# A change to a kernel

A Trainium2 kernel in Tile for eight cores. Each change is traced through the code before it is run; then its result is given, and at the end why.

## The inputs

From the reference program:

~~~python
kernel_name = 'mk_cond_resid_d4_seqx_r4_cc8392'
~~~

The reference program's inputs, by name, type and shape, before any split over the cores:

~~~text
x: bfloat16 [2, 1024, 256]
cond_8: bfloat16 [2, 8]
L0_cond_W_base: bfloat16 [256, 256]
L0_cond_b_base: bfloat16 [256]
L0_cond_As: bfloat16 [8, 16, 256]
L0_cond_Bs: bfloat16 [8, 256, 16]
L1_cond_weight: bfloat16 [8, 256, 256]
L1_cond_mask: bfloat16 [256, 256]
L1_cond_bias: bfloat16 [256]
L2_cond_skill_gate: bfloat16 [8, 256, 1024]
L2_cond_skill_up: bfloat16 [8, 256, 1024]
L2_cond_skill_down: bfloat16 [8, 1024, 256]
L2_cond_shared_gate: bfloat16 [256, 1024]
L2_cond_shared_up: bfloat16 [256, 1024]
L2_cond_shared_down: bfloat16 [1024, 256]
L3_cond_W_up: bfloat16 [8, 512, 256]
L3_cond_b_up: bfloat16 [8, 512]
L3_cond_W_gate: bfloat16 [8, 512, 256]
L3_cond_b_gate: bfloat16 [8, 512]
L3_cond_W_down: bfloat16 [8, 256, 512]
L3_cond_b_down: bfloat16 [8, 256]
~~~

## The kernel

This version passes the check below.

~~~python
import concourse.bass as bass
import concourse.tile as tile
from concourse import mybir
from concourse.libnrt import (
    PhysicalAddress,
    get_dma_mask_from_physical,
    logical_to_physical_core_id,
)
BF = mybir.dt.bfloat16
F32 = mybir.dt.float32
U32 = mybir.dt.uint32
ACT = mybir.ActivationFunctionType
OP = mybir.AluOpType
ET = mybir.EngineType
def input_shard_spec():
    return {
        "x": ("core_a", ("core_b", "hbm"), None),
        "cond_8": ("core_a", None),
        "L1_cond_weight": (None, ("core_b", "hbm"), None),
        "L1_cond_mask": (("core_b", "hbm"), None),
    }
CHUNKS = ((0, 128), (128, 64), (192, 64))
def kernel(tc, ins, outs):
    nc = tc.nc
    out = outs[0]
    with (
        tc.sbuf_pool(name="sb", bufs=1) as sb,
        tc.sbuf_pool(name="wk", bufs=3) as wk,
        tc.psum_pool(name="ps", bufs=7) as ps,
        tc.psum_pool(name="pacc", bufs=1) as pacc,
        tc.manual_schedule(engines={ET.PE, ET.Activation, ET.DVE, ET.SP, ET.Pool}),
    ):
        def T(shape, dt, name):
            return sb.tile(shape, dt, name=name)
        def P(name, dt=F32):
            n = 512 if dt == F32 else 1024
            return ps.tile([128, n], dt, name=name, tag="ps")
        mm = lambda o, l, r, start, stop: nc.tensor.matmul(o, lhsT=l, rhs=r, start=start, stop=stop, skip_group_check=True)
        lw = T([128, 4, 256], BF, "lw")
        nc.sync.dma_start(lw[:], ins["L1_cond_weight"].rearrange("(gp g2) o t -> (g2 o) gp t", g2=2))
        condb = T([128, 8], BF, "condb")
        nc.sync.dma_start(condb[:], ins["cond_8"][0, :].partition_broadcast(128))
        ident = T([128, 128], BF, "ident")
        nc.gpsimd.memset(ident[:], 1.0)
        mk = T([64, 256], BF, "mk")
        nc.gpsimd.dma_start(mk[:], ins["L1_cond_mask"][:, :])
        nc.gpsimd.affine_select(
            out=ident[:], in_=ident[:], pattern=[[-1, 128]], compare_op=OP.is_equal, fill=0.0, base=0, channel_multiplier=1
        )
        xs = T([128, 2, 256], BF, "xs")
        nc.gpsimd.dma_start(xs[:], ins["x"][0].rearrange("(t p) c -> p t c", p=128))
        bs = T([128, 2, 8, 16], BF, "bs")
        for k in range(2):
            nc.sync.dma_start(bs[:, k], ins["L0_cond_Bs"][:, k * 128 : (k + 1) * 128, :].rearrange("e p r -> p e r"))
        As = T([128, 256], BF, "As")
        nc.sync.dma_start(As[:], ins["L0_cond_As"].rearrange("e r c -> (e r) c"))
        wb = T([128, 2, 256], BF, "wb")
        nc.sync.dma_start(wb[:], ins["L0_cond_W_base"].rearrange("(k p) c -> p k c", p=128))
        ones = T([128, 512], BF, "ones")
        nc.vector.memset(ones[:], 1.0)
        def bias_row(nm, n, eng):
            t = T([128, n], BF, nm)
            eng.memset(t[:], 0.0)
            return t
        b0 = bias_row("b0", 256, nc.vector)
        nc.sync.dma_start(b0[0:1, :], ins["L0_cond_b_base"][:].unsqueeze(0))
        b1 = bias_row("b1", 256, nc.vector)
        nc.sync.dma_start(b1[0:1, :], ins["L1_cond_bias"][:].unsqueeze(0))
        eblk = T([128, 8], BF, "eblk")
        nc.gpsimd.memset(eblk[:], 2.0)
        for cm, b, st in ((1, 0, -16), (-1, 15, 16)):
            nc.gpsimd.affine_select(
                out=eblk[:], in_=eblk[:], pattern=[[st, 8]], compare_op=OP.is_ge, fill=0.0, base=b, channel_multiplier=cm
            )
        def spin(n, cols=512):
            d = P("spin")
            for _ in range(n):
                mm(d[:, 0:cols], ones[:, 0:128], ones[:, 0:cols], True, True)
        warm = T([1, 1], F32, "warm")
        nc.scalar.activation(warm[:], ones[0:1, 0:1], ACT.Gelu_apprx_tanh)
        istk = T([128, 64], BF, "istk")
        nc.vector.tensor_tensor(istk[:], ident[:, 0:64], ident[:, 64:128], OP.add)
        cstk = T([128, 4], BF, "cstk")
        for h in range(2):
            nc.vector.tensor_copy(
                cstk[h * 64 : (h + 1) * 64, :], condb[h * 64 : (h + 1) * 64, :].rearrange("p (g h) -> p h g", h=2)[:, h, :]
            )
        diag = T([128, 4, 64], BF, "diag")
        nc.vector.tensor_tensor(
            diag[:],
            istk[:].unsqueeze(1).broadcast_to([128, 4, 64]),
            cstk[:].unsqueeze(2).broadcast_to([128, 4, 64]),
            OP.mult,
        )
        spin(5)
        pm = P("pm", BF)
        for t in range(2):
            nc.tensor.transpose(pm[:, t * 64 : (t + 1) * 64], mk[:, t * 128 : (t + 1) * 128], ident[0:64, 0:64])
        mkT = T([128, 128], BF, "mkT")
        nc.scalar.copy(mkT[:], pm[:, 0:128])
        spin(1, 384)
        pwb = P("pwb")
        for gp in range(4):
            for t in range(2):
                mm(pwb[:, t * 64 : (t + 1) * 64], lw[:, gp, t * 128 : (t + 1) * 128], diag[:, gp, :], gp == 0 and t == 0, gp == 3)
        mine = T([128, 64, 2], BF, "mine")
        wq = T([128, 256, 2], BF, "wq")
        mx = T([128, 8], BF, "mx")
        idx = T([128, 8], U32, "idx")
        dlt = T([128, 1], F32, "dlt")
        th = T([128, 1], F32, "th")
        e8 = T([128, 8], F32, "e8")
        condr = T([128, 1], F32, "condr")
        Asx = T([128, 256], BF, "Asx")
        bsT = T([128, 256], BF, "bsT")
        nc.vector.max(mx[:], condb[:])
        nc.vector.max_index(idx[:], mx[:], condb[:])
        nc.vector.tensor_tensor(dlt[:], mx[:, 0:1], mx[:, 1:2], OP.subtract)
        nc.vector.tensor_tensor(e8[:], condb[:], eblk[:], OP.mult)
        nc.vector.tensor_reduce(condr[:], e8[:], axis=mybir.AxisListType.X, op=OP.add)
        nc.vector.tensor_scalar(Asx[:], As[:], condr[:, 0:1], None, OP.mult)
        nc.vector.tensor_tensor(
            mine[:].rearrange("p o t -> p t o"),
            pwb[:, 0:128].rearrange("p (t o) -> p t o", t=2),
            mkT[:].rearrange("p (t o) -> p t o", t=2),
            OP.mult,
        )
        nc.scalar.activation(th[:], dlt[:], ACT.Tanh, scale=0.5)
        def chip(arm):
            return arm.logical % 128 - arm.logical % 8, arm.logical % 8, arm.node_id_4 & 1
        def target(arm, base, rank, node):
            pd = logical_to_physical_core_id(base + rank, node, trn_type="TRN2")
            pa = PhysicalAddress.from_phys(pd)
            return dict(pid=pa.pnc, routing_id=pa.rid, dma_engine_mask=get_dma_mask_from_physical(arm.pa.phys, pd))
        with tc.collective(replica_groups=[list(range(8))], shared_outs=[wq[:]], sems=1, alternate_barrier_sems=True) as cx:
            for arm in tc.SwitchCoreId([ET.Pool], n=256):
                base, r, node = chip(arm)
                for d in range(1, 4):
                    cx.remote_dma(wq[:, (r % 4) * 64 : (r % 4 + 1) * 64, :], mine[:], remote_sem=cx.sems[0], **target(arm, base, (r & 4) + ((r + d) & 3), node))
                nc.gpsimd.tensor_copy(wq[:, (r % 4) * 64 : (r % 4 + 1) * 64, :], mine[:])
                cx.wait_inc(cx.sems[0], 48, acquire=[wq[:]])
        gw, uw, dw = [], [], []
        for e in range(3):
            gw.append(T([128, 2, 1024], BF, f"gw{e}"))
            uw.append(T([128, 2, 1024], BF, f"uw{e}"))
            dw.append(T([128, 8, 256], BF, f"dw{e}"))
        def load_gu(w_t, src, c0, c1):
            nc.sync.dma_start(w_t[:, :, c0:c1], src.rearrange("(k p) i -> p k i", p=128)[:, :, c0:c1])
        def load_d(e, d_s, k0, k1):
            nc.sync.dma_start(dw[e][:, k0:k1], d_s.rearrange("(k p) h -> p k h", p=128)[:, k0:k1])
        def pick(c):
            return nc.sync.value_load(idx[0:1, c : c + 1], min_val=0, max_val=7)
        load_gu(gw[0], ins["L2_cond_shared_gate"], 0, 512)
        r0 = pick(0)
        load_gu(uw[0], ins["L2_cond_shared_up"], 0, 512)
        load_d(0, ins["L2_cond_shared_down"], 0, 4)
        load_gu(gw[0], ins["L2_cond_shared_gate"], 512, 1024)
        load_gu(uw[0], ins["L2_cond_shared_up"], 512, 1024)
        load_d(0, ins["L2_cond_shared_down"], 4, 8)
        r1 = pick(1)
        for e, r in ((1, r0), (2, r1)):
            load_gu(gw[e], ins["L2_cond_skill_gate"][bass.ds(r, 1), :, :].rearrange("o h i -> (o h) i"), 0, 1024)
            load_gu(uw[e], ins["L2_cond_skill_up"][bass.ds(r, 1), :, :].rearrange("o h i -> (o h) i"), 0, 1024)
            load_d(e, ins["L2_cond_skill_down"][bass.ds(r, 1), :, :].rearrange("o i h -> (o i) h"), 0, 8)
        wuT = T([128, 2, 512], BF, "wuT")
        wgT = T([128, 2, 512], BF, "wgT")
        wdT = T([128, 4, 256], BF, "wdT")
        nc.sync.dma_start_transpose(wuT[:], ins["L3_cond_W_up"][bass.ds(r0, 1), :, :].rearrange("o h d -> (o h) d"))
        nc.sync.dma_start_transpose(wgT[:], ins["L3_cond_W_gate"][bass.ds(r0, 1), :, :].rearrange("o h d -> (o h) d"))
        nc.sync.dma_start_transpose(wdT[:], ins["L3_cond_W_down"][bass.ds(r0, 1), :, :].rearrange("o d h -> (o d) h"))
        bias = {}
        bcol = {}
        for nm, src, n in (("bu", "L3_cond_b_up", 512), ("bg", "L3_cond_b_gate", 512), ("bd", "L3_cond_b_down", 256)):
            bias[nm] = bias_row(nm, n, nc.gpsimd)
            nc.sync.dma_start(bias[nm][0:1, :], ins[src][bass.ds(r0, 1), :])
            bcol[nm] = T([128, n // 128], BF, nm + "c")
            nc.sync.dma_start(
                bcol[nm][:], ins[src][bass.ds(r0, 1), :].rearrange("o (c p) -> p (o c)", p=128), allow_slow_non_contiguous=True
            )
        buh = T([128, 4], F32, "buh")
        pb = P("pb", BF)
        for k in range(2):
            nc.tensor.transpose(pb[:, k * 128 : (k + 1) * 128], bs[:, k].rearrange("p e r -> p (e r)"), ident[:])
        nc.vector.tensor_copy(bsT[:], pb[:, 0:256])
        xT = T([128, 2, 256], BF, "xT")
        pt = P("pt", BF)
        for c in range(2):
            for t in range(2):
                nc.tensor.transpose(pt[:, c * 256 + t * 128 : c * 256 + (t + 1) * 128], xs[:, t, c * 128 : (c + 1) * 128], ident[:])
        nc.scalar.copy(xT[:].rearrange("p c t -> p (c t)"), pt[:, 0:512])
        wgt = T([128, 2], F32, "wgt")
        nc.vector.tensor_scalar(wgt[:, 0:1], th[:], 0.5, 0.5, OP.mult, OP.add)
        nc.vector.tensor_scalar(wgt[:, 1:2], th[:], -0.5, 0.5, OP.mult, OP.add)
        weT = T([128, 2, 256], BF, "weT")
        for c in range(2):
            pw = P("pw")
            for k in range(2):
                mm(pw[:, k * 128 : (k + 1) * 128], wb[:, k, c * 128 : (c + 1) * 128], ident[:], k == 0, False)
            mm(pw[:, 0:256], Asx[:, c * 128 : (c + 1) * 128], bsT[:], False, True)
            nc.vector.tensor_copy(weT[:, c, 0:128], pw[:, 0:128])
            nc.scalar.copy(weT[:, c, 128:256], pw[:, 128:256])
        def resid(dst, w_t, src, bias):
            pp = [[P("px") for _ in range(2)] for _ in range(2)]
            for h in range(2):
                for oc in range(2):
                    mm(pp[h][oc][:, 0:128], bias[:, oc * 128 : (oc + 1) * 128], ones[:, 0:128], True, False)
            for h in range(2):
                tk = slice(h * 128, (h + 1) * 128)
                for oc in range(2):
                    p = pp[h][oc][:, 0:128]
                    mm(p, ident[:], src[:, oc, tk], False, False)
                    for c in range(2):
                        mm(p, w_t(c, oc), src[:, c, tk], False, c == 1)
                    (nc.scalar.copy if oc else nc.vector.tensor_copy)(dst[:, oc, tk], p)
        x1 = T([128, 2, 256], BF, "x1")
        resid(x1, lambda c, oc: weT[:, c, oc * 128 : (oc + 1) * 128], xT, b0)
        x2 = T([128, 2, 256], BF, "x2")
        resid(x2, lambda t, oc: wq[:, oc * 128 : (oc + 1) * 128, t], x1, b1)
        acc = pacc.tile([128, 2, 256], F32, name="acc")
        seen = []
        def gate_up(e, c0, n, ibs):
            return gu_act(e, c0, n, ibs, *gu_mm(e, c0, n, ibs))
        def gu_mm(e, c0, n, ibs):
            pg = P("pg")
            pu = P("pu")
            for w_t, p_t in ((gw[e], pg), (uw[e], pu)):
                for j, ib in enumerate(ibs):
                    for hc in range(2):
                        mm(
                            p_t[:, j * n : (j + 1) * n],
                            w_t[:, hc, ib * 128 : (ib + 1) * 128],
                            x2[:, hc, c0 : c0 + n],
                            j == 0 and hc == 0,
                            hc == 1,
                        )
            return pg, pu
        def gu_halves(e, c0, n, ibs):
            pg = P("pg")
            pu = P("pu")
            m = n // 2
            for h in range(2):
                for w_t, p_t in ((gw[e], pg), (uw[e], pu)):
                    for j, ib in enumerate(ibs):
                        for hc in range(2):
                            mm(
                                p_t[:, j * n + h * m : j * n + (h + 1) * m],
                                w_t[:, hc, ib * 128 : (ib + 1) * 128],
                                x2[:, hc, c0 + h * m : c0 + (h + 1) * m],
                                h == 0 and j == 0 and hc == 0,
                                hc == 1,
                            )
            return pg, pu
        def gu_act(e, c0, n, ibs, pg, pu):
            m = n * len(ibs)
            gl = wk.tile([128, 512], BF, name="gl")
            nc.scalar.activation(gl[:, 0:m], pg[:, 0:m], ACT.Gelu_apprx_tanh)
            hid = wk.tile([128, 512], BF, name="hid")
            if e == 0:
                nc.vector.tensor_tensor(hid[:, 0:m], pu[:, 0:m], gl[:, 0:m], OP.mult)
            else:
                nc.vector.scalar_tensor_tensor(hid[:, 0:m], pu[:, 0:m], wgt[:, e - 1 : e], gl[:, 0:m], OP.mult, OP.mult)
            return hid
        def down(e, c0, n, ibs, hid):
            for j, ib in enumerate(ibs):
                for dc in range(2):
                    mm(
                        acc[:, dc, c0 : c0 + n],
                        dw[e][:, ib, dc * 128 : (dc + 1) * 128],
                        hid[:, j * n : (j + 1) * n],
                        not seen,
                        e == 2 and ib == 7,
                    )
                    seen.append(1)
        x3 = T([128, 2, 256], BF, "x3")
        res = [T([n, 256], BF, f"res{i}") for i, (_, n) in enumerate(CHUNKS)]
        def resid3(c0, n):
            nc.vector.tensor_tensor(x3[:, :, c0 : c0 + n], acc[:, :, c0 : c0 + n], x2[:, :, c0 : c0 + n], OP.add)
        us, tt, q, h3 = {}, {}, {}, {}
        for i, (_, n) in enumerate(CHUNKS):
            us[i] = T([128, 4, n], F32, f"us{i}")
            tt[i] = T([128, 4, n], BF, f"tt{i}")
            q[i] = T([128, 4, n], BF, f"q{i}")
            h3[i] = T([128, 4, n], BF, f"h3{i}")
        def proj0(i, w_t):
            c0, n = CHUNKS[i]
            p = P("p3")
            for hb in range(4):
                for dc in range(2):
                    mm(
                        p[:, hb * n : (hb + 1) * n],
                        w_t[:, dc, hb * 128 : (hb + 1) * 128],
                        x3[:, dc, c0 : c0 + n],
                        hb == 0 and dc == 0,
                        dc == 1,
                    )
            return p[:, 0 : 4 * n].rearrange("p (h n) -> p h n", h=4)
        def use_up(i, p):
            for hb in range(4):
                nc.scalar.activation(us[i][:, hb], p[:, hb], ACT.Identity, bias=buh[:, hb : hb + 1], scale=0.5)
            nc.scalar.activation(tt[i][:], us[i][:], ACT.Tanh)
        def use_gate(i, p):
            for hb in range(4):
                nc.vector.scalar_tensor_tensor(q[i][:, hb], p[:, hb], bcol["bg"][:, hb : hb + 1], us[i][:, hb], OP.add, OP.mult)
        def swish(i, hs):
            for sl in hs:
                nc.vector.scalar_tensor_tensor(h3[i][:, sl], tt[i][:, sl], 1.0, q[i][:, sl], OP.add, OP.mult)
        NC = CHUNKS[2][1]
        def bias2():
            pp = []
            for row in ("bu", "bg"):
                p = P("p3")
                for hb in range(4):
                    mm(p[:, hb * NC : (hb + 1) * NC], bias[row][:, hb * 128 : (hb + 1) * 128], ones[:, 0:NC], hb == 0, False)
                pp.append(p)
            return pp
        def proj2(i, pp):
            c0 = CHUNKS[i][0]
            for w_t, p in zip((wuT, wgT), pp):
                for hb in range(4):
                    for dc in range(2):
                        mm(
                            p[:, hb * NC : (hb + 1) * NC],
                            w_t[:, dc, hb * 128 : (hb + 1) * 128],
                            x3[:, dc, c0 : c0 + NC],
                            False,
                            dc == 1,
                        )
        def us_tt(i, pp, hs):
            pu = pp[0][:, 0 : 4 * NC].rearrange("p (h n) -> p h n", h=4)
            for sl in hs:
                nc.scalar.mul(us[i][:, sl], pu[:, sl], 0.5)
            for sl in hs:
                nc.scalar.activation(tt[i][:, sl], pu[:, sl], ACT.Tanh, scale=0.5)
        def q_(i, pp, hs):
            pg = pp[1][:, 0 : 4 * NC].rearrange("p (h n) -> p h n", h=4)
            for sl in hs:
                nc.vector.tensor_tensor(q[i][:, sl], pg[:, sl], us[i][:, sl], OP.mult)
        def final_pre(i, split):
            c0, n = CHUNKS[i]
            pos = [P("po") for _ in range(split)]
            w = 256 // split
            for k, po in enumerate(pos):
                mm(po[0:n, 0:w], ones[:, 0:n], bias["bd"][:, k * w : (k + 1) * w], True, False)
                for m in range(w // 128):
                    dc = k * (w // 128) + m
                    src = x3[:, dc, c0 : c0 + n]
                    mm(po[0:n, m * 128 : (m + 1) * 128], src, ident[:], False, False)
            return pos
        def final(i, pos):
            c0, n = CHUNKS[i]
            w = 256 // len(pos)
            order = [(hb, k) for hb in range(2) for k in range(len(pos))] + [(hb, k) for k in range(len(pos)) for hb in (2, 3)]
            for hb, k in order:
                h = h3[i][:, hb, :]
                mm(pos[k][0:n, 0:w], h, wdT[:, hb, k * w : (k + 1) * w], False, hb == 3)
            for k, po in enumerate(pos):
                ev = nc.vector.tensor_copy if i == 2 and k == 0 else nc.scalar.copy
                ev(res[i][:, k * w : (k + 1) * w], po[0:n, 0:w])
        A, B, C = CHUNKS
        steps = [(0, 0, 256, (2 * k, 2 * k + 1)) for k in range(4)]
        lo, hi, al = range(4), range(4, 8), range(8)
        steps += [(1, *A, lo), (1, *A, hi), (1, *B, al), (2, *A, lo), (2, *A, hi), (2, *B, al)]
        pend = []
        for k, s in enumerate(steps):
            hid = gu_act(*s, *(gu_mm if k else gu_halves)(*s))
            pend.append((*s, hid))
            while len(pend) > (2 if k < 3 else 1):
                down(*pend.pop(0))
        last = pend.pop()
        resid3(*A)
        nc.vector.tensor_scalar(buh[:], bcol["bu"][:], 0.5, None, OP.mult)
        s1, s2 = (1, *C, al), (2, *C, al)
        h1 = gate_up(*s1)
        use_up(0, proj0(0, wuT))
        pg0 = proj0(0, wgT)
        down(*last)
        use_gate(0, pg0)
        resid3(*B)
        swish(0, (slice(0, 2), slice(2, 4)))
        h2 = gate_up(*s2)
        use_up(1, proj0(1, wuT))
        use_gate(1, proj0(1, wgT))
        swish(1, (slice(0, 4),))
        down(*s1, h1)
        final(0, final_pre(0, 1))
        down(*s2, h2)
        resid3(*C)
        ppc = bias2()
        proj2(2, ppc)
        halves = (slice(0, 2), slice(2, 4))
        us_tt(2, ppc, halves)
        q_(2, ppc, halves)
        swish(2, halves)
        final(1, final_pre(1, 1))
        final(2, final_pre(2, 2))
        gat = [T([n, 8, 256], BF, f"gat{i}") for i, (_, n) in enumerate(CHUNKS)]
        out_v = out.rearrange("b (s q) d -> q (b s) d", q=256)
        with tc.collective(
            replica_groups=[list(range(8))], shared_outs=[g[:] for g in gat], sems=3, alternate_barrier_sems=True
        ) as cc:
            for arm in tc.SwitchCoreId([ET.Pool, ET.SP], n=256):
                base, r, node = chip(arm)
                if r:
                    for i in range(3):
                        cc.remote_dma(gat[i][:, r, :], res[i][:], remote_sem=cc.sems[i], **target(arm, base, 0, node))
                else:
                    cc.wait_entry_barrier(synchronizes=[g[:] for g in gat])
                    for i, (c0, n) in enumerate(CHUNKS):
                        nc.gpsimd.tensor_copy(gat[i][:, 0, :], res[i][:])
                        cc.wait_inc(cc.sems[i], 3 * 16 + 4 * 8, acquire=[gat[i][:]])
                        nc.sync.dma_start(out_v[c0 : c0 + n], gat[i][:])
~~~

## The check

Each version is built for the chip and then run in the instruction-level simulator with its race detector on. The run must end, and the outputs must be finite and agree with the reference within bounds. A version can fail by a data race, a semaphore race, a deadlock, NaN or inf, wrong values, a read of memory that it has not written, or a refusal by the build. The simulator fills memory that was never written with NaN and refuses most reads of bytes that still belong to an earlier tile. Tile gives a tile its slot at its first write; tiles of one tag take their slots in the order in which the code first writes them, while other ready work may be reordered; a deadlock over slots is found when the kernel is built.

## Change 1, to the kernel above

~~~diff
--- before.py
+++ after.py
@@ -19,7 +19,7 @@
         "L1_cond_weight": (None, ("core_b", "hbm"), None),
         "L1_cond_mask": (("core_b", "hbm"), None),
     }
-CHUNKS = ((0, 128), (128, 64), (192, 64))
+CHUNKS = ((0, 128), (128, 96), (224, 32))
 def kernel(tc, ins, outs):
     nc = tc.nc
     out = outs[0]
@@ -177,7 +177,7 @@
             nc.sync.dma_start(
                 bcol[nm][:], ins[src][bass.ds(r0, 1), :].rearrange("o (c p) -> p (o c)", p=128), allow_slow_non_contiguous=True
             )
-        buh = T([128, 4], F32, "buh")
+        bup = T([128, 4], F32, "bup")
         pb = P("pb", BF)
         for k in range(2):
             nc.tensor.transpose(pb[:, k * 128 : (k + 1) * 128], bs[:, k].rearrange("p e r -> p (e r)"), ident[:])
@@ -271,7 +271,8 @@
                         e == 2 and ib == 7,
                     )
                     seen.append(1)
-        x3 = T([128, 2, 256], BF, "x3")
+        x3 = T([128, 2, 352], BF, "x3")
+        nc.gpsimd.memset(x3[:, :, 256:352], 0.0)
         res = [T([n, 256], BF, f"res{i}") for i, (_, n) in enumerate(CHUNKS)]
         def resid3(c0, n):
             nc.vector.tensor_tensor(x3[:, :, c0 : c0 + n], acc[:, :, c0 : c0 + n], x2[:, :, c0 : c0 + n], OP.add)
@@ -279,8 +280,10 @@
         for i, (_, n) in enumerate(CHUNKS):
             us[i] = T([128, 4, n], F32, f"us{i}")
             tt[i] = T([128, 4, n], BF, f"tt{i}")
-            q[i] = T([128, 4, n], BF, f"q{i}")
-            h3[i] = T([128, 4, n], BF, f"h3{i}")
+            q[i] = T([128, 4, n], F32 if i == 2 else BF, f"q{i}")
+            h3[i] = T([128, 4, 128 if i == 2 else n], BF, f"h3{i}")
+        nc.gpsimd.memset(h3[2][:, :, CHUNKS[2][1] :], 0.0)
+        nc.gpsimd.tensor_scalar(wdT[:], wdT[:], 0.5, None, OP.mult)
         def proj0(i, w_t):
             c0, n = CHUNKS[i]
             p = P("p3")
@@ -296,10 +299,10 @@
             return p[:, 0 : 4 * n].rearrange("p (h n) -> p h n", h=4)
         def use_up(i, p):
             for hb in range(4):
-                nc.scalar.activation(us[i][:, hb], p[:, hb], ACT.Identity, bias=buh[:, hb : hb + 1], scale=0.5)
-            nc.scalar.activation(tt[i][:], us[i][:], ACT.Tanh)
-        def use_gate(i, p):
-            for hb in range(4):
+                nc.scalar.activation(us[i][:, hb], p[:, hb], ACT.Identity, bias=bup[:, hb : hb + 1])
+            nc.scalar.activation(tt[i][:], us[i][:], ACT.Tanh, scale=0.5)
+        def use_gate(i, p, hbs=range(4)):
+            for hb in hbs:
                 nc.vector.scalar_tensor_tensor(q[i][:, hb], p[:, hb], bcol["bg"][:, hb : hb + 1], us[i][:, hb], OP.add, OP.mult)
         def swish(i, hs):
             for sl in hs:
@@ -325,41 +328,37 @@
                             False,
                             dc == 1,
                         )
-        def us_tt(i, pp, hs):
-            pu = pp[0][:, 0 : 4 * NC].rearrange("p (h n) -> p h n", h=4)
+        def act2(pp, hs):
+            pu, pg = (p[:, 0 : 4 * NC].rearrange("p (h n) -> p h n", h=4) for p in pp)
+            nc.scalar.activation(tt[2][:], pu, ACT.Tanh, scale=0.5)
+            nc.vector.scalar_tensor_tensor(q[2][:], tt[2][:], 1.0, pu, OP.add, OP.mult)
             for sl in hs:
-                nc.scalar.mul(us[i][:, sl], pu[:, sl], 0.5)
-            for sl in hs:
-                nc.scalar.activation(tt[i][:, sl], pu[:, sl], ACT.Tanh, scale=0.5)
-        def q_(i, pp, hs):
-            pg = pp[1][:, 0 : 4 * NC].rearrange("p (h n) -> p h n", h=4)
-            for sl in hs:
-                nc.vector.tensor_tensor(q[i][:, sl], pg[:, sl], us[i][:, sl], OP.mult)
+                nc.vector.tensor_tensor(h3[2][:, sl, 0:NC], pg[:, sl], q[2][:, sl], OP.mult)
         def final_pre(i, split):
             c0, n = CHUNKS[i]
+            m_ = 128 if i == 2 else n
             pos = [P("po") for _ in range(split)]
             w = 256 // split
             for k, po in enumerate(pos):
-                mm(po[0:n, 0:w], ones[:, 0:n], bias["bd"][:, k * w : (k + 1) * w], True, False)
+                mm(po[0:m_, 0:w], ones[:, 0:m_], bias["bd"][:, k * w : (k + 1) * w], True, False)
                 for m in range(w // 128):
                     dc = k * (w // 128) + m
-                    src = x3[:, dc, c0 : c0 + n]
-                    mm(po[0:n, m * 128 : (m + 1) * 128], src, ident[:], False, False)
+                    mm(po[0:m_, m * 128 : (m + 1) * 128], x3[:, dc, c0 : c0 + m_], ident[:], False, False)
             return pos
         def final(i, pos):
             c0, n = CHUNKS[i]
+            m_ = 128 if i == 2 else n
             w = 256 // len(pos)
             order = [(hb, k) for hb in range(2) for k in range(len(pos))] + [(hb, k) for k in range(len(pos)) for hb in (2, 3)]
             for hb, k in order:
-                h = h3[i][:, hb, :]
-                mm(pos[k][0:n, 0:w], h, wdT[:, hb, k * w : (k + 1) * w], False, hb == 3)
+                mm(pos[k][0:m_, 0:w], h3[i][:, hb, :], wdT[:, hb, k * w : (k + 1) * w], False, hb == 3)
             for k, po in enumerate(pos):
                 ev = nc.vector.tensor_copy if i == 2 and k == 0 else nc.scalar.copy
                 ev(res[i][:, k * w : (k + 1) * w], po[0:n, 0:w])
         A, B, C = CHUNKS
         steps = [(0, 0, 256, (2 * k, 2 * k + 1)) for k in range(4)]
         lo, hi, al = range(4), range(4, 8), range(8)
-        steps += [(1, *A, lo), (1, *A, hi), (1, *B, al), (2, *A, lo), (2, *A, hi), (2, *B, al)]
+        steps += [(1, *A, lo), (1, *A, hi), (1, *B, lo), (1, *B, hi), (2, *A, lo), (2, *A, hi), (2, *B, lo)]
         pend = []
         for k, s in enumerate(steps):
             hid = gu_act(*s, *(gu_mm if k else gu_halves)(*s))
@@ -368,30 +367,33 @@
                 down(*pend.pop(0))
         last = pend.pop()
         resid3(*A)
-        nc.vector.tensor_scalar(buh[:], bcol["bu"][:], 0.5, None, OP.mult)
-        s1, s2 = (1, *C, al), (2, *C, al)
-        h1 = gate_up(*s1)
+        nc.vector.tensor_copy(bup[:], bcol["bu"][:])
+        sb2, s1, s2 = (2, *B, hi), (1, *C, al), (2, *C, al)
+        hb2 = gate_up(*sb2)
+        down(*last)
         use_up(0, proj0(0, wuT))
         pg0 = proj0(0, wgT)
-        down(*last)
-        use_gate(0, pg0)
+        down(*sb2, hb2)
+        use_gate(0, pg0, (0, 1))
         resid3(*B)
+        use_gate(0, pg0, (2, 3))
         swish(0, (slice(0, 2), slice(2, 4)))
+        h1 = gate_up(*s1)
+        pu1 = proj0(1, wuT)
+        pg1 = proj0(1, wgT)
+        use_up(1, pu1)
+        use_gate(1, pg1)
         h2 = gate_up(*s2)
-        use_up(1, proj0(1, wuT))
-        use_gate(1, proj0(1, wgT))
         swish(1, (slice(0, 4),))
+        final(0, final_pre(0, 1))
         down(*s1, h1)
-        final(0, final_pre(0, 1))
+        po1 = final_pre(1, 1)
         down(*s2, h2)
         resid3(*C)
+        final(1, po1)
         ppc = bias2()
         proj2(2, ppc)
-        halves = (slice(0, 2), slice(2, 4))
-        us_tt(2, ppc, halves)
-        q_(2, ppc, halves)
-        swish(2, halves)
-        final(1, final_pre(1, 1))
+        act2(ppc, (slice(0, 2), slice(2, 4)))
         final(2, final_pre(2, 2))
         gat = [T([n, 8, 256], BF, f"gat{i}") for i, (_, n) in enumerate(CHUNKS)]
         out_v = out.rearrange("b (s q) d -> q (b s) d", q=256)
~~~

### Trace

1. Hunks in order.
 - `CHUNKS`: (128,64),(192,64) become (128,96),(224,32). This resizes `res`, `gat`, `us`, `tt`, `q`, `h3` and every slice built from c0, n.
 - `buh` becomes `bup`, still [128,4] F32.
 - `x3` grows to 352 columns, and Pool zeroes 256:352.
 - `q[2]` is F32. `h3[2]` has 128 columns per block, its tail zeroed by Pool. Pool halves `wdT` in place.
 - `use_up` drops scale 0.5 and puts it in the Tanh. `use_gate` takes `hbs`.
 - `act2` replaces `us_tt`, `q_` and `swish(2)`.
 - `final_pre` and `final` use m_=128 rows for chunk 2.
 - `steps` splits B into lo and hi. The tail order of PE, ACT and DVE work changes, with tag "ps" tiles in a new order.

2. Chunk arithmetic. 128+96+32 = 256, with starts 0, 128, 224. For B with four blocks, `gu_mm` writes columns j*96 up to 384, inside one bank of 512 fp32. C with eight blocks reaches 8*32 = 256. `proj0(1)` reaches 4*96 = 384, and `bias2` 4*32 = 128. `gl` and `hid` hold 512 columns, so m of 512, 384 and 256 all fit.

3. Is every expert contribution added once? Expert 0 covers all 256 columns over k=0..3. Expert 1: A lo, A hi, B lo, B hi in `steps`, and `s1` for C. Expert 2: A lo, A hi, B lo in `steps`, then `sb2` = (2,B,hi), then `s2`. The loop ends at k=10 with one pending entry, (2,B,lo). (2,A,hi) was popped at that trip, so `resid3(*A)` reads a complete A. `down(*last)` and `down(*sb2, hb2)` precede `resid3(*B)`. `down(*s1, h1)` and `down(*s2, h2)` precede `resid3(*C)`. Nothing is missing or doubled.

4. The accumulator bits. `not seen` is true for the first `down` matmul only, which clears the bank's bits. The Trainium skill's PSUM page says later matmuls without that flag overwrite where the bit is clear and add where set. Expert 0 touches all columns of both dc halves first: dc=0 overwrites 0:256 and dc=1 overwrites 256:512. Later narrow pieces add. DVE reads of `acc` at `resid3` lie in the same bank as later PE writes; Tile orders same-bank accesses of two engines within a tensor, so `down(*s1, h1)` starts after `resid3(*B)`. No collision follows.

5. Can the seven "ps" slots deadlock in the new tail? Tiles in write order: t1,t2 (sb2), t3,t4 (`proj0(0)`), t5,t6 (s1), t7 `pu1`, t8 `pg1`, t9,t10 (s2), t11 po0, t12 po1, t13,t14 `ppc`, t15,t16 the two chunk-2 outputs.
 - t8 needs t1, released by `sb2`'s gelu and needing only t1's matmuls. t9 needs t2, freed by `hb2`'s multiply. t10 needs t3, freed by `use_up(0)`.
 - t11 has a slot at the latest when t4 is freed by `use_gate(0, pg0, (2, 3))`. On DVE that stands behind `resid3(*B)`, which needs `down(*sb2, hb2)`; PE issues that before t5. No cycle.
 - t12 has one at the latest with t5 (gelu of s1) and t13 with t6 (multiply of s1), t14 at the latest with t7 (`use_up(1)`), t15 with t8 (`use_gate(1)`), t16 with t9 (gelu of s2). Each consumer depends on PE work standing earlier than the requesting tile.

6. Do the queues cross? ACT: gelu sb2, use_up(0), gelu s1, use_up(1), gelu s2, copies of final(0), final(1), Tanh of `act2`, last copy. `final(0)` on PE needs `swish(0)`, which DVE runs before `h1`'s multiply. `final(1)` needs `swish(1)`, which DVE runs before `resid3(*C)`. `proj0(1)` needs `resid3(*B)`, already closed. `hid` has three slots: at `hb2` only `last` is pending, and at `h2` only `h1`. No wait points forward.

7. The factor of two. Before: us = (u+b)/2, h3 = (tanh(us)+1)*(g+bg)*us. Now us = u+b, tanh(0.5*us) is the same, so h3 doubles. Chunk 2: q = (tanh(pu/2)+1)*pu and h3 = pg*q, also doubled, with both biases placed by `bias2`. `wdT` times 0.5 compensates all three chunks, and halving bf16 is exact outside the smallest range. `bup` is an unscaled copy of `bcol["bu"]`. The values agree.

8. Is `wdT` halved before use? `nc.gpsimd.tensor_scalar(wdT[:], wdT[:], 0.5, ...)` stands after the `dma_start_transpose` into it and before the first `final`; Tile tracks both edges. It reads and writes SBUF with the same partitions per Q7 core, so the PSUM ban and the skill's cross-core Pool hazard do not apply. Pool waits there on an SP load; the `bias_row` memsets SP needs come earlier on Pool, and Pool's next duty is the last collective. No loop.

9. Padding reads. `final_pre(2)` reads x3[:, dc, 224:352]: 224:256 from `resid3(*C)`, 256:352 from the memset, exactly 96 columns. `h3[2][:, hb, :]`: 0:32 from `act2`, both halves of hb, and 32:128 from the memset. The tail rows of `po` hold bias only, and `po[0:n, 0:w]` with n=32 leaves them unread. No unwritten byte is read.

10. Operand legality in `act2`. The `scalar_tensor_tensor` has `tt[2]` in SBUF and `pu` in PSUM; the next `tensor_tensor` has `pg` in PSUM and `q[2]` in SBUF. One PSUM tensor each, as the PSUM page requires. The ACT read and the DVE read of `pu` share a bank but are ordered through `tt[2]`. `us[2]` is now created and never accessed; it takes no slot, since a slot comes at first write. Whether the builder objects to such a tile is not printed.

11. Collective counts. `cc.wait_inc(cc.sems[i], 3 * 16 + 4 * 8, ...)` implies 16 and 8 engines by sender. The change leaves `target` and its masks from `get_dma_mask_from_physical` alone, so the counts hold as with 128. `gat[i]` and `res[i]` share n, and `out_v[c0 : c0 + n]` covers 256 rows. SBUF growth is under 2 KiB per partition.

12. Weighing. No fault was found. The riskiest new access is `final`'s full-width read of `h3[2]` against the halved `wdT`, closed by `nc.gpsimd.memset(h3[2][:, :, CHUNKS[2][1] :], 0.0)` and the tracked in-place scale. What is left open is the untouched `us[2]` tile. The forecast is a pass.

Verdict before the run: it passes the check (chance of passing: 87 in 100).

### Result

The version passed the check.

## Why change 1 passed

A near version deadlocked:

~~~text
concourse.bass_interp.DeadlockException: Deadlock detected!
Tile buc_1532 (needed by I-1913, InstTensorCopy from kernel.py::370) is waiting for a slot of tag 'buc' (without tag= or offset=, a tile's tag is its name) of pool 'sb' (bufs=1); all of that tag's slots are held by buc_1520.
If the tiles on a line above must be live at the same time, raise bufs= for their tag or give some of them another tag.
Core 0, ins I-1935, InstTensorScalarPtr from kernel.py::261 deadlocked waiting for instruction I-1913, InstTensorCopy from kernel.py::370 to start in instruction I-1935
[cut]
~~~

From that version to this one (the hunks that bear on the fault; 3 others are left out):

~~~diff
--- before.py
+++ after.py
@@ -178,5 +178,5 @@
                 bcol[nm][:], ins[src][bass.ds(r0, 1), :].rearrange("o (c p) -> p (o c)", p=128), allow_slow_non_contiguous=True
             )
-        buc = T([128, 4], F32, "buc")
+        bup = T([128, 4], F32, "bup")
         pb = P("pb", BF)
         for k in range(2):
@@ -368,5 +368,5 @@
         last = pend.pop()
         resid3(*A)
-        nc.vector.tensor_copy(buc[:], bcol["bu"][:])
+        nc.vector.tensor_copy(bup[:], bcol["bu"][:])
         sb2, s1, s2 = (2, *B, hi), (1, *C, al), (2, *C, al)
         hb2 = gate_up(*sb2)
~~~

The version holds because the new tile has a name of its own: `bup = T([128, 4], F32, "bup")`. The loop over `bcol` names its tiles `nm + "c"`, so `bcol["bu"]` is already called `buc`.

The near version also named the F32 tile `"buc"`. The message gives the deciding rule: without `tag=` or `offset=`, a tile's tag is its name, and pool `sb` has `bufs=1`. Two tiles therefore had one slot between them.

`nc.vector.tensor_copy(buc[:], bcol["bu"][:])` had to take that slot for its output while reading the tile that held it. The message names `buc_1520` as holder and `buc_1532` as wanted by I-1913, an InstTensorCopy. That `buc_1520` is `bcol["bu"]` follows from the names in the code. The slot could be freed only after the copy had read its source, and the copy could not start without the slot. I-1935 waited for I-1913 to start.

With `"bup"`, source and output have separate slots. The kernel before the change was protected by the name `"buh"`. The other names from that loop, `bu`, `bg`, `bd`, `bgc` and `bdc`, do not meet `bup`. The near version is a build deadlock, so it gives no program for a chip; the passing version on a chip is not run.

The trace in hindsight. Steps 5 and 6 closed the tail's "ps" slots and queue order, and steps 7 to 9 the doubled values and padding reads. Missing was the name: steps 1 and 7 treat `bup` only by shape and value, and no step compares it with `nm + "c"`, the place where a near version broke.

Recounted: 11 steps leave (2,B,lo) pending; the chunk-2 read of `x3` is 32 + 96 = 128 columns; `x3`, `q` and `h3` grow by 384 + 256 + 768 = 1408 bytes per partition.

Step 10 left open whether the builder objects to the unused `us[2]`; the pass settles that it does not. Step 11's engine counts rest on `get_dma_mask_from_physical`, which is left out; the simulator accepted them.

To carry over. When a change names or renames a tile in a `bufs=1` pool, compare the name with every name there, including those built by string addition, because a tile without `tag=` or `offset=` shares the slot of any other such tile of the same name. A copy from one such tile into the other cannot start.
